# A change to a kernel

A Trainium2 kernel in raw Bass. Each change is traced through the code before it is run; then its result is given, and at the end why.

## The inputs

From the reference program:

~~~python
kernel_name = 'mk_sandwich_d1_jaxref_r4_6e304d'
~~~

The reference program's inputs, by name, type and shape:

~~~text
L0_attn_x: float32 [8, 1024, 256]
L0_attn_norm_w: float32 [256]
L0_attn_in_proj_w: float32 [256, 1024]
L0_attn_conv_w: float32 [512, 1, 4]
L0_attn_conv_b: float32 [512]
L0_attn_A_log: float32 [512, 16]
L0_attn_D: float32 [512]
L0_attn_x_proj_w: float32 [512, 33]
L0_attn_dt_proj_w: float32 [1, 512]
L0_attn_dt_proj_b: float32 [512]
L0_attn_out_proj_w: float32 [512, 256]
L0_ffn_gate_weight: float32 [16, 256]
L0_ffn_e_bias: float32 [16]
L0_ffn_gate_proj: float32 [16, 128, 256]
L0_ffn_up_proj: float32 [16, 128, 256]
L0_ffn_down_proj: float32 [16, 256, 128]
~~~

## The kernel

This version passes the check below. Parts that the changes do not touch are left out, as marked.

~~~python
from contextlib import ExitStack
import numpy as np
import concourse.bass as bass
from concourse import mybir
F32 = mybir.dt.float32
I32 = mybir.dt.int32
ALU = mybir.AluOpType
ACT = mybir.ActivationFunctionType
AX = mybir.AxisListType
P = 128
BATCH, SEQ, DM = (8, 1024, 256)
DI, NS, TAPS = (512, 16, 4)
NE, NG, DE, TOPK, TOPG = (16, 4, 128, 4, 2)
CH = 512
TB = CH // P
KM = DM // P
MT = DI // P
HALVES = SEQ // CH
NC = BATCH * HALVES
SG = 4
CB = P // SG
NSIG = NS // SG
NBETA = P // CB
GPC = MT * NSIG
NGRP = NC * GPC
HIST = TAPS - 1
NH, NTH, NWD = (3, 4, 4)
DVE_CONV = (0, 1)
PE_CONV = (2, 3)
MOFF = 10
LATE2 = GPC - MOFF
LN_EPS, RMS_EPS = (1e-05, 1e-06)
RSQRT_MAGIC = float(1597463007)
RSQRT_K = 0.375 ** 0.5
assert NSIG == 4 and NBETA == 4 and MT == 4 and NE == GPC and KM == 2 and TB == 4
FILLS = ['b2', 'k2', 'r0', 'r1', 'b3', 'k3', 'z0', 'xp', 'x0', 'x1', 'rt', 'db', 'ct', 'z1', 'z2', 'z3', 'xT0', 'xT1', 'b0', 'b1']
E_FILLS = ('xT0', 'xT1', 'b0', 'b1')
FIRST_FILLS = ['b2', 'b3', 'k2', 'k3', 'z0', 'xp', 'db', 'z1', 'z2', 'z3', 'xT0', 'xT1', 'b0', 'b1']
P_FILLS = ('r0', 'r1', 'x0', 'x1', 'rt', 'ct')
FREED_BY = dict(xT0='xT0', xT1='xT1', b0='tap0', b1='tap1', b2='raw2', b3='raw3', k2='tap2', k3='tap3', z0='z0', z1='z1', z2='z2', z3='z3', xp='xd', db='dt', r0='rev0', r1='rev1', x0='x2T0', x1='x2T1', rt='ex', ct='cmT')
def in_e(p):
    return 0 <= p + 2 < NC
def in_f(p):
    return 0 <= p + 1 < NC
def in_p(p):
    return 0 <= p - 1 < NC
def fills_of(p):
    if p == -1:
        return FIRST_FILLS
    return [f for f in FILLS if (in_e(p) if f in E_FILLS else in_p(p) if f in P_FILLS else in_f(p))]
FILL_NO = {pf: k for k, pf in enumerate([(p, f) for p in range(-2, NC + 1) for f in fills_of(p)])}
FILL_AT = {k: pf for pf, k in FILL_NO.items()}
NFP = 5
def bank_no(p, f):
    return FILL_NO[p, f] % NFP if p < 0 else 0
def rsqrt_names(tag):
    return [f'{tag}_{s}' for s in ('guess', 'a0', 't0', 'q0', 'y0', 'a1', 't1', 'y1')]
class Steps:
    def __init__(self, sem, names, first=None):
        self.sem, self.names, self.per, self.first = (sem, names, len(names), first or names)
        assert len(set(names)) == len(names) and set(names) == set(self.first)
    def at(self, c, name):
        return c * self.per + (self.names if c else self.first).index(name) + 1
def sandwich_kernel(nc, x, w_in, w_out, w_gu, w_dn, w_x, w_rt, cols, alog, ebias, consts, sel_dt, out):
    with ExitStack() as ctx:
        def sb(name, shape, dt=F32):
            return ctx.enter_context(nc.sbuf_tensor(name, shape, dt))
        def pb(name):
            return ctx.enter_context(nc.psum_tensor(name, [P, 512], F32))
        def sem(name):
            return ctx.enter_context(nc.semaphore(name))
        def scratch(name, shape):
            return nc.dram_tensor(name, shape, F32, kind='Internal').ap()
# ... lines 74 to 77 left out
        def tokens(t, c):
            return t.rearrange('(c b p) h -> c p b h', b=TB, p=P)[c]
        def channels(t, c):
            return t.rearrange('(c m p) t -> c p m t', m=MT, p=P)[c]
# ... lines 82 to 88 left out
        A = sb('A', [P, GPC * NBETA])
# ... lines 90 to 103 left out
        DX = sb('DX', [P, MT, CH])
# ... lines 105 to 107 left out
        R = flat[:, 0:8 * TB * NE].rearrange('p (k e) -> p k e', k=8)
        my = sb('my', [P, TB, DM])[:, :, :]
        xd_cm = sb('xd_cm', [64 + NE, CH])
        xd, cmT = (xd_cm[0:2 * NS + 1, :], xd_cm[64:64 + NE, :])
        XB = sb('XB', [P, MT, HIST + CH])
        dt = XB[:, :, HIST:HIST + CH]
        XC = sb('XC', [P, 2, MT, CH])
        SZ = sb('SZ', [P, 2, MT, CH])
        e_s = sb('e_s', [P, TB])
        n_sq = sb('n_sq', [P, 3 * TB])
        n_v = sb('n_v', [P, 4 * TB])
        n_a = sb('n_a', [P, 4 * TB])
        n_nm = sb('n_nm', [P, 4, 4 * TB])
        n_rs = sb('n_rs', [P, 4, 4 * TB])
        n_nb = sb('n_nb', [P, 4, 4 * TB])
        dtr = sb('dtr', [P, 2, NBETA, CH])
        dxr = sb('dxr', [P, 2, NBETA, CH])
        Bb = sb('Bb', [P, NSIG, CH])
        Cb = sb('Cb', [P, NSIG, CH])
        hs = sb('hs', [P, NH, NBETA, CH])
        carry = sb('carry', [P, GPC * NBETA])
        x1 = sb('x1', [P, 2, TB, DM])
        x2T = sb('x2T', [P, 2, KM, CH])
        p_s = sb('p_s', [P, TB])
        b_s = sb('b_s', [P, TB])
        p_w = sb('p_w', [P, 3, TB])
        p_nb = sb('p_nb', [P, TB])
        top8 = sb('top8', [P, TB, 8])
        comb = sb('comb', [P, TB * NE])
        picked = sb('picked', [P, TB, NE + 1])
        th = sb('th', [P, NTH, CH])
        cmb = sb('cmb', [P, 2, CH])
        z_s = sb('z_s', [P, 3, TB])
        z_w = sb('z_w', [P, 3, TB])
        z_nb = sb('z_nb', [P, TB])
        dA = [pb('dA0'), pb('dA1')]
        Y, Gp, Up, FP = (pb('Y'), pb('Gp'), pb('Up'), pb('FP'))
        MY = [pb('MY0'), pb('MY1')]
        banks = [FP, Gp, Up, MY[0], MY[1]]
        n_dve = Steps(sem('n_dve'), rsqrt_names('r') + ['nb'])
        e_act = Steps(sem('e_act'), ['sum', 'nm', 'sq', 'var', 'xr'])
        f_act = Steps(sem('f_act'), ['xT0', 'xT1', 'raw0', 'tap0', 'raw1', 'tap1', 'raw2', 'tap2', 'raw3', 'tap3', 'z0', 'silu_x', 'xd', 'dt', 'z1', 'z2', 'z3'],
            ['xT0', 'xT1', 'raw0', 'tap0', 'raw1', 'tap1', 'raw2', 'raw3', 'tap2', 'tap3', 'silu_x', 'z0', 'xd', 'dt', 'z1', 'z2', 'z3'])
        s_gate = sem('s_gate')
        f_dve = Steps(sem('f_dve'), [f'c{k}{m}' for m in DVE_CONV for k in range(HIST)] + ['hist', 'dx'])
        fp_full = sem('fp_full')
        s_u, s_dA, s_h, s_keep, s_c, s_y, y_gate = (sem(k) for k in ('s_u', 's_dA', 's_h', 's_keep', 's_c', 's_y', 'y_gate'))
        route = ['score', 'sfc', 'ps', 'hs', 'gs', 'geq', 'ggt', 'gq', 'gr', 'tmp', 'top', 'le', 'eq', 'nle', 'cs', 'ok', 'oke', 'sel', 'w', 'ws', 'wr']
        p_dve = Steps(sem('p_dve'), rsqrt_names('q') + ['Bnb'] + route)
        p_act = Steps(sem('p_act'), ['xn0', 'xn1', 'rev0', 'nm0', 'rev1', 'nm1', 'sq', 'var', 'ro', 'sq2', 'var2', 'x2', 'x2T0', 'x2T1', 'ex', 'sig', 'comb', 'cmT'])
        m_g, m_u, m_d, m_th, m_v, m_w, m_a = (sem(k) for k in ('m_g', 'm_u', 'm_d', 'm_th', 'm_v', 'm_w', 'm_a'))
        z_act = Steps(sem('z_act'), ['my', 'nm', 'sq', 'var', 'zn'])
        z_dve = Steps(sem('z_dve'), rsqrt_names('r') + ['nb'])
        ld_w, ld_w2, w_act, w_dve = (sem(k) for k in ('ld_w', 'ld_w2', 'w_act', 'w_dve'))
        ld_xin = sem('ld_xin')
        ld_x = [sem(f'ld_x{k}') for k in range(2)]
        ld_dt = [sem(f'ld_dt{k}') for k in range(2)]
        ld_dx = [sem(f'ld_dx{k}') for k in range(4)]
        ld_B = [sem(f'ld_B{s}') for s in range(NSIG)]
        ld_C = [sem(f'ld_C{s}') for s in range(NSIG)]
        ld_cm = [sem(f'ld_cm{k}') for k in range(2)]
        ld_wd = [sem(f'ld_wd{k}') for k in range(NWD)]
        st_dt, st_dx, st_xd, st_cm = (sem(k) for k in ('st_dt', 'st_dx', 'st_xd', 'st_cm'))
        st_out = [sem(f'st_out{k}') for k in range(2)]
        dt_0, dx_0, st_dt0, st_dx0 = (sem(k) for k in ('dt_0', 'dx_0', 'st_dt0', 'st_dx0'))
        x1_sum, out_sum, z_add = (sem(k) for k in ('x1_sum', 'out_sum', 'z_add'))
        block = ctx.enter_context(nc.Block())
        early = [(Cst, consts), (Cols, cols), (Win, w_in), (A, alog), (Wx, w_x), (SelDt, sel_dt)]
        late = [(Wout, w_out), (Wrt, w_rt), (Ebias, ebias), (Wgu, w_gu)]
        def bank(p, f):
            return banks[bank_no(p, f)]
        def filled(p, f):
            return FILL_NO[p, f] + 1
        slots = {GPC + MOFF + q: [q] for q in range(NC * NE)}
        last = GPC * (NC - 1) + MOFF
        for G in range(last, last + NE):
            slots[G] = []
        for e in range(NE):
            slots[last + (e // 2 if e < 2 * LATE2 else e - LATE2 + 4)].append((NC - 2) * NE + e)
        def experts_at(G):
            return slots.get(G, [])
        def groups():
            for p in range(-2, NC + 2):
                for g in range(GPC):
                    yield (p, g, p * GPC + g)
        @block.sync
        def _(sp):
            def load_weights(lot, done):
                for t, src in lot:
                    sp.dma_start(t[tuple((slice(None) for _ in src.shape))], src).then_inc(done, 16)
            def load_xin(c):
                if c > 0:
                    sp.wait_ge(fp_full, filled(c - 3, 'xT1'))
                sp.dma_start(xin[:, :, :], tokens(x, c)).then_inc(ld_xin, 16)
            def load_dt(M):
                if M == 0:
                    sp.wait_ge(st_dt0, 16)
                elif M == 1:
                    sp.wait_ge(st_dt, 16)
                elif M % MT == 0:
                    sp.wait_ge(st_dt, 16 * (M // MT + 1))
                if M >= 2:
                    sp.wait_ge(s_dA, (M - 1) * NSIG * NBETA)
                src = dt_d.rearrange('(M c b) t -> M c (b t)', b=NBETA, c=CB)[M]
                sp.dma_start(dtr[:, M % 2, :, :].rearrange('p b t -> p (b t)'), src.unsqueeze(1).broadcast_to([CB, SG, NBETA * CH])).then_inc(ld_dt[M % 2], 16)
# ... lines 213 to 223 left out
            def load_B(c, s):
                if s == 0:
                    sp.wait_ge(st_xd, 16 * (c + 1))
                if c > 0:
                    sp.wait_ge(s_u, c * GPC - NSIG + s + 1)
                src = bc_d.rearrange('(c k s g) t -> c k s g t', c=NC, k=2, s=NSIG)[c, 0, s]
                sp.dma_start(Bb[:, s, :], src.unsqueeze(0).broadcast_to([CB, SG, CH])).then_inc(ld_B[s], 16)
            def load_C(c, s):
                if c > 0:
                    sp.wait_ge(s_c, c * GPC - NSIG + s + 1)
                src = bc_d.rearrange('(c k s g) t -> c k s g t', c=NC, k=2, s=NSIG)[c, 1, s]
                sp.dma_start(Cb[:, s, :], src.unsqueeze(0).broadcast_to([CB, SG, CH])).then_inc(ld_C[s], 16)
            def load_cm(q):
                if q % NE == 0:
                    sp.wait_ge(st_cm, 16 * (q // NE + 1))
                if q >= 2:
                    sp.wait_ge(m_a, q - 1)
                sp.dma_start(cmb[:, q % 2, :], cm_d[q].partition_broadcast(P)).then_inc(ld_cm[q % 2], 16)
            def load_wd(q):
                if q >= NWD:
                    sp.wait_ge(m_d, q - NWD + 1)
                sp.dma_start(Wdn[:, q % NWD, :], w_dn[:, q % NE, :]).then_inc(ld_wd[q % NWD], 16)
# ... lines 246 to 265 left out
                load_C(0, 1)
                load_B(0, 3)
            load_xin(0)
            load_weights(early, ld_w)
            for p, g, G in groups():
                c = p + 1
                for q in experts_at(G - 1):
                    load_cm(q)
                for q in experts_at(G):
                    load_wd(q)
                if p == -1 and g == 8:
                    first_part()
                if in_f(p) and p >= 0:
                    if g == 8:
                        sp.wait_ge(f_act.sem, f_act.at(c, 'xd'))
                        sp.dma_start(bc_d.rearrange('(c r) t -> c r t', c=NC)[c], xd[0:2 * NS, :]).then_inc(st_xd, 16)
                    if g == 10:
                        sp.wait_ge(f_act.sem, f_act.at(c, 'dt'))
                        sp.dma_start(channels(dt_d, c), dt).then_inc(st_dt, 16)
                    if g == 11:
                        sp.wait_ge(f_dve.sem, f_dve.at(c, 'dx'))
                        sp.dma_start(channels(dx_d, c), DX[:, :, :]).then_inc(st_dx, 16)
                if in_p(p) and g == 10:
                    sp.wait_ge(p_act.sem, p_act.at(p - 1, 'cmT'))
                    sp.dma_start(cm_d.rearrange('(c e) t -> c e t', c=NC)[p - 1], cmT[:, :]).then_inc(st_cm, 16)
                if 0 <= p < NC:
                    M = p * MT
                    if g in (4, 8):
                        load_dt(M + g // NSIG + 1)
                        load_dx(M + g // NSIG + 1, 0)
                        load_dx(M + g // NSIG + 1, 1)
                    if g in (0, 1):
                        load_C(p, g + 2)
                if in_f(p) and p >= 0 and g >= 12:
                    load_B(c, g - 12)
                if in_p(p) and p < NC and g == 7:
                    sp.wait_ge(x1_sum, p)
                    sp.dma_start(tokens(out, p - 1), x1[:, (p - 1) % 2, :, :]).then_inc(st_out[(p - 1) % 2], 16)
                if g == 14 and p - 2 == NC - 1:
                    sp.wait_ge(z_add, 1)
                    sp.dma_start(tokens(out, NC - 1), my).then_inc(st_out[(NC - 1) % 2], 16)
                if g == 1 and 0 < p + 2 < NC:
                    load_xin(p + 2)
                if in_f(p) and p >= 0 and g == 13:
                    load_dt(c * MT)
                    load_dx(c * MT, 0)
                    load_dx(c * MT, 1)
                if in_f(p) and p >= 0 and g == 14:
                    load_C(c, 0)
                if g == 15:
                    if 0 <= p < NC:
                        if p >= 2:
                            sp.wait_ge(st_out[p % 2], 16 * (p // 2))
                            sp.wait_ge(p_act.sem, p_act.at(p - 2, 'x2'))
                        sp.dma_start(x1[:, p % 2, :, :], tokens(x, p)).then_inc(ld_x[p % 2], 16)
                    if in_f(p) and p >= 0:
                        load_C(c, 1)
                if 0 <= p < NC and g == 0:
                    load_dt(p * MT + 1)
                    load_dx(p * MT + 1, 0)
                    load_dx(p * MT + 1, 1)
                if p == 0 and g == 2:
                    load_weights(late, ld_w2)
            for k in range(2):
                sp.wait_ge(st_out[k], 16 * (NC // 2))
            sp.wait_ge(out_sum, 16 * (NC - 1))
        @block.tensor
        def _(pe):
            pe.wait_ge(ld_w, 16 * len(early))
            def bank_free(p, f):
                k = max((n for n in range(FILL_NO[p, f]) if bank_no(*FILL_AT[n]) == bank_no(p, f)), default=None)
                if k is not None:
                    p0, f0 = FILL_AT[k]
                    if f0 in P_FILLS:
                        pe.wait_ge(p_act.sem, p_act.at(p0 - 1, FREED_BY[f0]))
                    else:
                        pe.wait_ge(f_act.sem, f_act.at(p0 + (2 if f0 in E_FILLS else 1), FREED_BY[f0]))
            def e_turn(p, q):
                c = p + 2
                bank_free(p, f'xT{q}')
                if q == 0:
                    pe.wait_ge(e_act.sem, e_act.at(c, 'xr'))
                for b in range(TB):
                    mm = pe.transpose(bank(p, f'xT{q}')[:, b * P:(b + 1) * P], xin[:, b, q * P:(q + 1) * P], ident)
                mm.then_inc(fp_full, 1)
            def f_in(p, f):
                c = p + (2 if f in E_FILLS else 1)
                bank_free(p, f)
                if f == 'b0':
                    pe.wait_ge(f_act.sem, f_act.at(c, 'xT1'))
                    if c == 0:
                        pe.wait_ge(w_dve, 1)
                c0 = (int(f[1]) + (MT if f[0] == 'z' else 0)) * P
                for q in range(KM):
                    mm = pe.matmul(bank(p, f)[:, :], Win[:, q, c0:c0 + P], xT[:, q, :], start=q == 0, stop=q == KM - 1)
                mm.then_inc(fp_full, 1)
            def f_conv(p, m):
                c = p + 1
                bank_free(p, f'k{m}')
                pe.wait_ge(f_act.sem, f_act.at(c, f'raw{m}'))
                if m == PE_CONV[0] and c > 0:
                    pe.wait_ge(f_dve.sem, f_dve.at(c - 1, 'hist'))
                if m == PE_CONV[0] and c == 0:
                    pe.wait_ge(w_dve, 2)
                for k in range(TAPS):
                    mm = pe.matmul(bank(p, f'k{m}')[:, :], Kdiag[:, PE_CONV.index(m) * TAPS + k, :], XB[:, m, k:k + CH], start=k == 0, stop=k == TAPS - 1)
                mm.then_inc(fp_full, 1)
            def f_x(p):
                c = p + 1
                bank_free(p, 'xp')
                pe.wait_ge(f_act.sem, f_act.at(c, 'silu_x'))
                for m in range(MT):
                    mm = pe.matmul(bank(p, 'xp')[0:2 * NS + 1, :], Wx[:, m, :], XC[:, c % 2, m, :], start=m == 0, stop=m == MT - 1)
                mm.then_inc(fp_full, 1)
            def f_dt(p):
                c = p + 1
                bank_free(p, 'db')
                pe.wait_ge(f_act.sem, f_act.at(c, 'xd'))
                pe.matmul(bank(p, 'db')[:, :], SelDt[:, :], xd[:, :], start=True, stop=True).then_inc(fp_full, 1)
            def p_out(p, k):
                c = p - 1
                bank_free(p, f'r{k}')
                if k == 0:
                    pe.wait_ge(p_act.sem, p_act.at(c, 'xn1'))
                    pe.wait_ge(y_gate, (c + 1) * MT)
                for b in (2 * k, 2 * k + 1):
                    o = FP[:, (b % 2) * DM:(b % 2 + 1) * DM]
                    for m in range(MT):
                        pe.matmul(o, SZ[:, c % 2, m, b * P:(b + 1) * P], Wout[:, m, :], start=m == 0, stop=False)
                    mm = pe.matmul(o, ident, rn[:, b, :], start=False, stop=True)
                mm.then_inc(fp_full, 1)
            def p_turn(p, q):
                c = p - 1
                bank_free(p, f'x{q}')
                if q == 0:
                    pe.wait_ge(p_act.sem, p_act.at(c, 'x2'))
                for b in range(TB):
                    mm = pe.transpose(FP[:, b * P:(b + 1) * P], rn[:, b, q * P:(q + 1) * P], ident)
                mm.then_inc(fp_full, 1)
            def p_route(p):
                c = p - 1
                bank_free(p, 'rt')
                pe.wait_ge(p_act.sem, p_act.at(c, 'x2T1'))
                for b in range(TB):
                    for q in range(KM):
                        mm = pe.matmul(FP[:, b * NE:(b + 1) * NE], x2T[:, c % 2, q, b * P:(b + 1) * P], Wrt[:, q, :], start=q == 0, stop=q == KM - 1)
                mm.then_inc(fp_full, 1)
            def p_comb(p):
                c = p - 1
                bank_free(p, 'ct')
                pe.wait_ge(p_act.sem, p_act.at(c, 'comb'))
                for b in range(TB):
                    mm = pe.transpose(FP[0:NE, b * P:(b + 1) * P], comb[:, b * NE:(b + 1) * NE], ident)
                mm.then_inc(fp_full, 1)
            def gate(q):
                c, e = divmod(q, NE)
                if e == 0:
                    pe.wait_ge(p_act.sem, p_act.at(c, 'x2T1'))
                if q >= 1:
                    pe.wait_ge(m_v, q)
                for k in range(KM):
                    mm = pe.matmul(Gp[:, :], Wgu[:, k, e, 0:DE], x2T[:, c % 2, k, :], start=k == 0, stop=k == KM - 1)
                mm.then_inc(m_g, 1)
            def up(q):
                c, e = divmod(q, NE)
                if q >= 1:
                    pe.wait_ge(m_w, q)
                for k in range(KM):
                    mm = pe.matmul(Up[:, :], Wgu[:, k, e, DE:2 * DE], x2T[:, c % 2, k, :], start=k == 0, stop=k == KM - 1)
                mm.then_inc(m_u, 1)
            def down(q):
                c, e = divmod(q, NE)
                pe.wait_ge(m_a, q + 1)
                pe.wait_ge(ld_wd[q % NWD], 16 * (q // NWD + 1))
                if e == 0 and c > 0:
                    pe.wait_ge(z_act.sem, z_act.at(c - 1, 'my'))
                for b in range(TB):
                    mm = pe.matmul(MY[b // 2][:, (b % 2) * DM:(b % 2 + 1) * DM], th[:, q % NTH, b * P:(b + 1) * P], Wdn[:, q % NWD, :], start=e == 0 and b % 2 == 0, stop=e == NE - 1 and b % 2 == 1)
                mm.then_inc(m_d, 1)
# ... lines 445 to 453 left out
                pe.wait_ge(s_c, G + 1)
                for beta in range(NBETA):
                    mm = pe.matmul(Y[beta * CB:(beta + 1) * CB, :], sel_y, hs[:, G % NH, beta, :], start=False, stop=s == NSIG - 1, tile_position=(0, beta * CB))
                mm.then_inc(s_y, 1)
            def first_part():
                e_turn(-2, 0)
                e_turn(-2, 1)
                f_in(-2, 'b0')
                f_in(-2, 'b1')
                f_in(-1, 'b2')
                f_in(-1, 'b3')
                f_conv(-1, 2)
                f_conv(-1, 3)
                f_in(-1, 'z0')
                f_x(-1)
                f_dt(-1)
                for m in range(1, MT):
                    f_in(-1, f'z{m}')
                e_turn(-1, 0)
                e_turn(-1, 1)
                f_in(-1, 'b0')
                f_in(-1, 'b1')
            first_part()
            for p, g, G in groups():
                if p < 0:
                    continue
                F, R_ = (in_f(p), in_p(p))
                now = experts_at(G)
                if p == 1 and g == 2:
                    pe.wait_ge(ld_w2, 16 * len(late))
                if 0 <= G - 2 < NGRP:
                    add_states(G - 2)
                if now:
                    gate(now[0])
                    up(now[0])
                if F and g in (0, 4, 5, 11):
                    f_in(p, {0: 'b2', 4: 'b3', 5: 'z0', 11: 'z2'}[g])
                if F and g == 9:
                    f_dt(p)
                if F and g == 7:
                    f_x(p)
                if R_ and g in (2, 3):
                    p_out(p, g - 2)
                if R_ and g == 8:
                    p_turn(p, 1)
                if R_ and g == 10:
                    p_comb(p)
                if in_e(p) and g == 13:
                    e_turn(p, 1)
                if in_e(p) and g in (14, 15):
                    f_in(p, f'b{g - 14}')
                for q in experts_at(G - 2):
                    down(q)
                if R_ and g == 7:
                    p_turn(p, 0)
                if R_ and g == 8:
                    p_route(p)
                if F and g in (0, 4):
                    f_conv(p, PE_CONV[g // 4])
                if F and g in (10, 11):
                    f_in(p, {10: 'z1', 11: 'z3'}[g])
                if in_e(p) and g == 12:
                    e_turn(p, 0)
                if len(now) == 2:
                    gate(now[1])
                    up(now[1])
        @block.scalar
        def _(act):
            def decay(h):
                G, beta = divmod(h, NBETA)
                M = G // NSIG
                if h % (NSIG * NBETA) == 0:
                    act.wait_ge(ld_dt[M % 2], 16 * (M // 2 + 1))
                if h >= 2:
                    act.wait_ge(s_h, h - 1)
                k = h % (GPC * NBETA)
                act.activation(dA[h % 2][:, :], dtr[:, M % 2, beta, :], ACT.Exp, scale=A[:, k:k + 1]).then_inc(s_dA, 1)
            def tanh(q):
                act.wait_ge(m_g, q + 1)
                if q >= NTH:
                    act.wait_ge(m_d, q - NTH + 1)
                act.activation(th[:, q % NTH, :], Gp[:, :], ACT.Tanh, scale=0.5).then_inc(m_th, 1)
            def squares(x, sq, nm, waste):
                for b in range(TB):
                    ins = act.activation(waste[b], x[:, b, :], ACT.Square, bias=nm[:, b:b + 1], accum_out=sq[:, b:b + 1])
                return ins
            def variance(v, sq):
                return act.activation(v, sq, ACT.Copy, scale=1.0 / DM, bias=LN_EPS)
            dx_half = [flat[:, (TB + b) * DM:(TB + b + 1) * DM] for b in range(TB)]
            xb_half = [XB[:, b // 2, HIST + b % 2 * DM:HIST + (b % 2 + 1) * DM] for b in range(TB)]
            def e_sums(c):
                act.wait_ge(ld_xin, 16 * (c + 1))
                for b in range(TB):
                    ins = act.activation(xin[:, b, :], xin[:, b, :], ACT.Copy, accum_out=e_s[:, b:b + 1])
                ins.then_inc(e_act.sem, 1)
            def e_squares(c):
                if c >= 2:
                    act.wait_ge(st_dx, 16 * min(c - 1, NC))
                act.wait_ge(e_act.sem, e_act.at(c, 'sum'))
                act.activation(n_nm[:, c % 4, 0:2 * TB].rearrange('p (k b) -> p k b', k=2), e_s[:, :].unsqueeze(1).broadcast_to([P, 2, TB]), ACT.Copy, scale=-1.0 / DM).then_inc(e_act.sem, 1)
                act.wait_ge(e_act.sem, e_act.at(c, 'nm'))
                squares(xin, n_sq[:, 0:TB], n_nm[:, c % 4, TB:2 * TB], dx_half).then_inc(e_act.sem, 1)
                act.wait_ge(e_act.sem, e_act.at(c, 'sq'))
                act.activation(n_v[:, 0:TB], n_sq[:, 0:TB], ACT.Copy, scale=(1.0 + RMS_EPS) / DM, bias=LN_EPS * RMS_EPS)
                variance(n_v[:, TB:2 * TB], n_sq[:, 0:TB]).then_inc(e_act.sem, 1)
            def e_norm(c):
                act.wait_ge(n_dve.sem, n_dve.at(c, 'nb'))
                for b in range(TB):
                    ins = act.activation(xin[:, b, :], xin[:, b, :], ACT.Identity, scale=n_rs[:, c % 4, b:b + 1], bias=n_nb[:, c % 4, b:b + 1])
                ins.then_inc(e_act.sem, 1)
            def e_xT(p, q):
                act.wait_ge(fp_full, filled(p, f'xT{q}'))
                act.activation(xT[:, q, :], bank(p, f'xT{q}')[:, :], ACT.Copy).then_inc(f_act.sem, 1)
            def f_b(p, m):
                c = p + (2 if m in DVE_CONV else 1)
                act.wait_ge(fp_full, filled(p, f'b{m}'))
                if m == 0 and c > 0:
                    act.wait_ge(f_dve.sem, f_dve.at(c - 1, 'dx'))
                    act.wait_ge(st_dt, 16 * c)
                act.activation(XB[:, m, HIST:], bank(p, f'b{m}')[:, :], ACT.Copy).then_inc(f_act.sem, 1)
                if m in DVE_CONV:
                    if c >= 2:
                        act.wait_ge(s_y, (c - 2) * GPC + m * NSIG + 1)
                    act.activation(XC[:, c % 2, m, :], bank(p, f'b{m}')[:, :], ACT.Identity, scale=conv_w[:, m, HIST:HIST + 1], bias=conv_b[:, m:m + 1]).then_inc(f_act.sem, 1)
            def f_tap(p, m):
                c = p + 1
                act.wait_ge(fp_full, filled(p, f'k{m}'))
                if c >= 2:
                    act.wait_ge(s_y, (c - 2) * GPC + m * NSIG + 1)
                act.activation(XC[:, c % 2, m, :], bank(p, f'k{m}')[:, :], ACT.Identity, bias=conv_b[:, m:m + 1]).then_inc(f_act.sem, 1)
            def f_z(p, m):
                c = p + 1
                act.wait_ge(fp_full, filled(p, f'z{m}'))
                act.activation(SZ[:, c % 2, m, :], bank(p, f'z{m}')[:, :], ACT.Copy).then_inc(f_act.sem, 1)
            def f_silu(p):
                c = p + 1
                act.wait_ge(f_dve.sem, f_dve.at(c, f'c{HIST - 1}{DVE_CONV[-1]}'))
                act.wait_ge(f_act.sem, f_act.at(c, f'tap{PE_CONV[-1]}'))
                act.activation(XC[:, c % 2, :, :], XC[:, c % 2, :, :], ACT.Silu).then_inc(f_act.sem, 1)
            def f_silu_z(p):
                c = p + 1
                act.wait_ge(f_act.sem, f_act.at(c, 'z3'))
                act.activation(SZ[:, c % 2, :, :], SZ[:, c % 2, :, :], ACT.Silu).then_inc(s_gate, 1)
            def f_xd(p):
                c = p + 1
                act.wait_ge(fp_full, filled(p, 'xp'))
                if c > 0:
                    act.wait_ge(st_xd, 16 * c)
                act.activation(xd[:, :], bank(p, 'xp')[0:2 * NS + 1, :], ACT.Copy).then_inc(f_act.sem, 1)
            def f_softplus(p):
                c = p + 1
                act.wait_ge(fp_full, filled(p, 'db'))
                act.wait_ge(f_dve.sem, f_dve.at(c, 'hist'))
                for m in range(MT):
                    ins = act.activation(dt[:, m, :], bank(p, 'db')[:, :], ACT.Softplus, scale=dt_w[:, m:m + 1], bias=dt_b[:, m:m + 1])
                    if c == 0 and m == 0:
                        ins.then_inc(dt_0, 1)
                ins.then_inc(f_act.sem, 1)
            def keep_ends(G):
                k = G % GPC * NBETA
                act.wait_ge(s_h, (G + 1) * NBETA)
                act.activation(carry[:, k:k + NBETA], hs[:, G % NH, :, CH - 1], ACT.Copy).then_inc(s_keep, 1)
            def p_xn(p, k):
                c = p - 1
                if k == 0:
                    act.wait_ge(ld_x[c % 2], 16 * (c // 2 + 1))
                    act.wait_ge(n_dve.sem, n_dve.at(c, 'nb'))
                    act.wait_ge(st_dx, 16 * min(p + 1, NC))
                for b in (2 * k, 2 * k + 1):
                    ins = act.activation(rn[:, b, :], x1[:, c % 2, b, :], ACT.Identity, scale=n_rs[:, c % 4, TB + b:TB + b + 1], bias=n_nb[:, c % 4, TB + b:TB + b + 1])
                ins.then_inc(p_act.sem, 1)
            def p_rev(p, k):
                act.wait_ge(fp_full, filled(p, f'r{k}'))
                for b in (2 * k, 2 * k + 1):
                    ins = act.activation(rn[:, b, :], FP[:, b % 2 * DM:(b % 2 + 1) * DM], ACT.Copy, accum_out=p_s[:, b:b + 1])
                ins.then_inc(p_act.sem, 1)
            def p_squares(p, k):
                c = p - 1
                act.wait_ge(p_act.sem, p_act.at(c, f'rev{k}'))
                nm = n_nm[:, (p + 2) % 4, 2 * TB:3 * TB]
                act.activation(nm[:, 2 * k:2 * k + 2], p_s[:, 2 * k:2 * k + 2], ACT.Copy, scale=-1.0 / DM).then_inc(p_act.sem, 1)
                act.wait_ge(e_act.sem, e_act.at(min(p + 2, NC - 1), 'sq'))
                act.wait_ge(p_act.sem, p_act.at(c, f'nm{k}'))
                for b in (2 * k, 2 * k + 1):
                    ins = act.activation(dx_half[b], rn[:, b, :], ACT.Square, bias=nm[:, b:b + 1], accum_out=n_sq[:, TB + b:TB + b + 1])
                if k == 1:
                    ins.then_inc(p_act.sem, 1)
                    act.wait_ge(p_act.sem, p_act.at(c, 'sq'))
                    variance(n_v[:, 2 * TB:3 * TB], n_sq[:, TB:2 * TB]).then_inc(p_act.sem, 1)
            def p_squares2(p):
                act.wait_ge(x1_sum, p)
                squares(x1[:, (p - 1) % 2, :, :], b_s, n_nm[:, (p - 1) % 4, TB:2 * TB], dx_half).then_inc(p_act.sem, 1)
                act.wait_ge(p_act.sem, p_act.at(p - 1, 'sq2'))
                variance(p_w[:, 0, :], b_s[:, :]).then_inc(p_act.sem, 1)
            def p_ro(p):
                c = p - 1
                act.wait_ge(n_dve.sem, n_dve.at(p + 2, 'nb'))
                for b in range(TB):
                    ins = act.activation(rn[:, b, :], rn[:, b, :], ACT.Identity, scale=n_rs[:, (p + 2) % 4, 2 * TB + b:2 * TB + b + 1], bias=n_nb[:, (p + 2) % 4, 2 * TB + b:2 * TB + b + 1])
                ins.then_inc(p_act.sem, 1)
            def p_x2(p):
                c = p - 1
                act.wait_ge(p_dve.sem, p_dve.at(c, 'Bnb'))
                for b in range(TB):
                    ins = act.activation(rn[:, b, :], x1[:, c % 2, b, :], ACT.Identity, scale=p_w[:, 1, b:b + 1], bias=p_nb[:, b:b + 1])
                ins.then_inc(p_act.sem, 1)
            def p_x2T(p, k):
                c = p - 1
                act.wait_ge(fp_full, filled(p, f'x{k}'))
                if k == 0 and c >= 2:
                    act.wait_ge(m_u, (c - 1) * NE)
                act.activation(x2T[:, c % 2, k, :], FP[:, :], ACT.Copy).then_inc(p_act.sem, 1)
            def p_sig(p):
                c = p - 1
                act.wait_ge(fp_full, filled(p, 'rt'))
                act.activation(R[:, 0, :], FP[:, 0:TB * NE], ACT.Exp, scale=-1.0).then_inc(p_act.sem, 1)
                act.wait_ge(p_act.sem, p_act.at(c, 'ex'))
                act.activation(R[:, 0, :], R[:, 0, :], ACT.Copy, bias=1.0).then_inc(p_act.sem, 1)
            def p_comb(p):
                c = p - 1
                act.wait_ge(p_dve.sem, p_dve.at(c, 'wr'))
                if c > 0:
                    act.wait_ge(fp_full, filled(p - 1, 'ct'))
                for b in range(TB):
                    ins = act.activation(comb[:, b * NE:(b + 1) * NE], picked[:, b, 0:NE], ACT.Copy, scale=R[:, 7, 2 * TB + b:2 * TB + b + 1])
                ins.then_inc(p_act.sem, 1)
            def p_cmT(p):
                act.wait_ge(fp_full, filled(p, 'ct'))
                if p >= 2:
                    act.wait_ge(st_cm, 16 * (p - 1))
                act.activation(cmT[:, :], FP[0:NE, :], ACT.Copy, scale=0.5).then_inc(p_act.sem, 1)
            def z_my(c):
                p = c + 2
                act.wait_ge(m_d, (c + 1) * NE)
                if c > 0:
                    act.wait_ge(out_sum, 16 * c)
                for b in range(TB):
                    ins = act.activation(my[:, b, :], MY[b // 2][:, b % 2 * DM:(b % 2 + 1) * DM], ACT.Copy, accum_out=z_s[:, 0, b:b + 1])
                ins.then_inc(z_act.sem, 1)
            def z_squares(c):
                if c < NC - 2:
                    act.wait_ge(st_dx, 16 * min(c + 4, NC))
                    nm, sq, waste, v = (n_nm[:, (c + 5) % 4, 3 * TB:], n_sq[:, 2 * TB:], dx_half, n_v[:, 3 * TB:])
                else:
                    act.wait_ge(st_dt, 16 * NC)
                    act.wait_ge(f_dve.sem, f_dve.at(NC - 1, 'dx'))
                    nm, sq, waste, v = (z_s[:, 2, :], z_s[:, 1, :], xb_half, z_w[:, 0, :])
                act.wait_ge(z_act.sem, z_act.at(c, 'my'))
                act.activation(nm, z_s[:, 0, :], ACT.Copy, scale=-1.0 / DM).then_inc(z_act.sem, 1)
                act.wait_ge(z_act.sem, z_act.at(c, 'nm'))
                squares(my, sq, nm, waste).then_inc(z_act.sem, 1)
                act.wait_ge(z_act.sem, z_act.at(c, 'sq'))
                variance(v, sq).then_inc(z_act.sem, 1)
            def z_norm(c):
                if c < NC - 2:
                    act.wait_ge(n_dve.sem, n_dve.at(c + 5, 'nb'))
                    rs, nb = (t[:, (c + 5) % 4, 3 * TB:] for t in (n_rs, n_nb))
                else:
                    act.wait_ge(z_dve.sem, z_dve.at(c - (NC - 2), 'nb'))
                    rs, nb = (z_w[:, 1, :], z_nb)
                for b in range(TB):
                    ins = act.activation(my[:, b, :], my[:, b, :], ACT.Identity, scale=rs[:, b:b + 1], bias=nb[:, b:b + 1])
                ins.then_inc(z_act.sem, 1)
            def first_part():
                e_sums(0)
                e_squares(0)
                act.wait_ge(ld_w, 16 * len(early))
                act.activation(A[:, :], A[:, :], ACT.Exp).then_inc(w_act, 1)
                e_norm(0)
                e_xT(-2, 0)
                e_xT(-2, 1)
                f_b(-2, 0)
                f_b(-2, 1)
                f_b(-1, 2)
                f_b(-1, 3)
                e_sums(1)
                e_squares(1)
                act.activation(comb[:, 0:1], Cols[:, 0:1], ACT.Silu)
                f_tap(-1, 2)
                f_tap(-1, 3)
                f_silu(-1)
                e_norm(1)
                f_z(-1, 0)
                act.activation(comb[:, 1:2], Cols[:, 0:1], ACT.Softplus)
                f_xd(-1)
                f_softplus(-1)
                for m in range(1, MT):
                    f_z(-1, m)
                f_silu_z(-1)
                act.wait_ge(w_dve, 3)
                decay(0)
                decay(1)
                e_xT(-1, 0)
                e_xT(-1, 1)
            first_part()
            for p, g, G in groups():
                if p < 0:
                    continue
                F, R_ = (in_f(p), in_p(p))
                if 0 <= p < NC:
                    decay(G * NBETA + 2)
                    decay(G * NBETA + 3)
                if len(experts_at(G - 1)) == 2:
                    tanh(experts_at(G - 1)[1])
                if R_ and g in (3, 4):
                    p_rev(p, g - 3)
                if R_ and g == 4:
                    p_squares(p, 1)
                if R_ and g == 8:
                    p_x2T(p, 0)
                if R_ and g == 9:
                    p_sig(p)
                if F and g == 5:
                    f_tap(p, PE_CONV[1])
                if F and g in (11, 12):
                    f_z(p, {11: 1, 12: 3}[g])
                if R_ and g == 7:
                    p_x2(p)
                if in_e(p) and g == 13:
                    e_xT(p, 1)
                if 0 <= p + 2 < NC and g == 3:
                    e_squares(p + 2)
                if g == 15 and 0 <= p - 2 < NC - 2:
                    z_squares(p - 2)
                if g == 5 and 0 <= p - 3 < NC - 2:
                    z_norm(p - 3)
                if g == 12 and NC - 2 <= p - 2 < NC:
                    z_squares(p - 2)
                if 0 <= G + 1 < NGRP:
                    decay((G + 1) * NBETA)
                    decay((G + 1) * NBETA + 1)
                if experts_at(G):
                    tanh(experts_at(G)[0])
                if 0 <= p < NC and p % HALVES < HALVES - 1:
                    keep_ends(G)
                if p == 0 and g == 0:
                    f_b(-1, 0)
                    f_b(-1, 1)
                if F and g in (0, 4):
                    f_b(p, 2 + g // 4)
                if F and g == 1:
                    f_tap(p, PE_CONV[0])
                if R_ and g in (0, 1):
                    p_xn(p, g)
                if 0 <= p + 2 < NC and g == 2:
                    e_sums(p + 2)
                if R_ and g == 3:
                    p_squares(p, 0)
                if R_ and g == 5:
                    p_squares2(p)
                if R_ and g == 4:
                    p_ro(p)
                if F and g == 5:
                    f_z(p, 0)
                if F and g == 6:
                    f_silu(p)
                if F and g == 7:
                    f_xd(p)
                if R_ and g == 8:
                    p_x2T(p, 1)
                if in_e(p) and g == 8:
                    e_norm(p + 2)
                if F and g == 9:
                    f_softplus(p)
                if R_ and g == 9:
                    p_comb(p)
                if R_ and g == 10:
                    p_cmT(p)
                if F and g == 11:
                    f_z(p, 2)
                if g == 11 and 0 <= p - 2 < NC:
                    z_my(p - 2)
                if g == 12 and NC - 2 <= p - 2 < NC:
                    z_norm(p - 2)
                if in_e(p) and g == 12:
                    e_xT(p, 0)
                if F and g == 13:
                    f_silu_z(p)
                if in_e(p) and g in (14, 15):
                    f_b(p, g - 14)
        @block.gpsimd
        def _(pool):
            def weigh(q):
                pool.wait_ge(m_w, q + 1)
                pool.wait_ge(ld_cm[q % 2], 16 * (q // 2 + 1))
                pool.tensor_tensor(th[:, q % NTH, :], th[:, q % NTH, :], cmb[:, q % 2, :], ALU.mult).then_inc(m_a, 1)
            def add_out(c):
                pool.wait_ge(z_act.sem, z_act.at(c, 'zn'))
                pool.wait_ge(st_out[c % 2], 16 * (c // 2 + 1))
                pool.dma_start(tokens(out, c), my, accum_op=ALU.add).then_inc(out_sum, 16)
            def read_out(G):
                c, m, s = (G // GPC, G // NSIG % MT, G % NSIG)
                if m == 0:
                    pool.wait_ge(ld_C[s], 16 * (c + 1))
                if c % HALVES < HALVES - 1:
                    pool.wait_ge(s_keep, c // HALVES * GPC + G % GPC + 1)
                else:
                    pool.wait_ge(s_h, (G + 1) * NBETA)
                pool.tensor_tensor(hs[:, G % NH, :, :], hs[:, G % NH, :, :], Cb[:, s, :].unsqueeze(1).broadcast_to([P, NBETA, CH]), ALU.mult).then_inc(s_c, 1)
            for p, g, G in groups():
                if g == 10 and 0 <= p - 3 < NC - 2:
                    add_out(p - 3)
                if g == 13 and p - 2 == NC - 2:
                    add_out(p - 2)
                if 0 <= G < NGRP:
                    pool.wait_ge(s_u, G + 1)
                for q in experts_at(G - 2):
                    weigh(q)
                if 0 <= G - 1 < NGRP:
                    read_out(G - 1)
        @block.vector
        def _(dve):
            def prepare():
                dve.wait_ge(ld_w, 16 * len(early))
                for q in range(KM):
                    ins = dve.tensor_scalar(Win[:, q, :], Win[:, q, :], norm_w[:, q:q + 1], None, ALU.mult)
                ins.then_inc(w_dve, 1)
                for m in range(MT):
                    dve.tensor_scalar(Ddiag[:, m, :], to_y, d_col[:, m:m + 1], None, ALU.mult)
# ... lines 873 to 881 left out
                def done(name):
                    dve.wait_ge(steps.sem, steps.at(c, f'{tag}_{name}'))
# ... lines 884 to 899 left out
            def norms(p):
                i = p + 2
                E, R_, Z = (i < NC, in_p(p), 0 <= p - 3 < NC - 2)
                c0, c1 = (0 if E else 2 * TB, (4 if Z else 3 if R_ else 2) * TB)
                if E:
                    dve.wait_ge(e_act.sem, e_act.at(i, 'var'))
                if Z:
                    dve.wait_ge(z_act.sem, z_act.at(p - 3, 'var'))
                if R_:
                    dve.wait_ge(p_act.sem, p_act.at(p - 1, 'var'))
                newton(n_dve, i, 'r', n_v[:, c0:c1], n_rs[:, i % 4, c0:c1], n_a[:, c0:c1])
                dve.tensor_tensor(n_nb[:, i % 4, c0:c1], n_nm[:, i % 4, c0:c1], n_rs[:, i % 4, c0:c1], ALU.mult).then_inc(n_dve.sem, 1)
# ... lines 912 to 921 left out
            def keep_history(p):
                c = p + 1
                dve.wait_ge(f_dve.sem, f_dve.at(c, f'c{HIST - 1}{DVE_CONV[-1]}'))
                dve.wait_ge(fp_full, filled(p, f'k{PE_CONV[-1]}'))
                if c % HALVES < HALVES - 1:
                    dve.tensor_scalar(XB[:, :, 0:HIST], XB[:, :, CH:CH + HIST], 1.0, None, ALU.mult).then_inc(f_dve.sem, 1)
                else:
                    dve.memset(XB[:, :, 0:HIST], 0.0).then_inc(f_dve.sem, 1)
            def f_dx(p):
# ... lines 931 to 935 left out
                if in_p(p):
                    dve.wait_ge(p_act.sem, p_act.at(p - 1, 'comb'))
                if c == 0:
                    dve.tensor_tensor(DX[:, 1:, :], dt[:, 1:, :], XC[:, 0, 1:, :], ALU.mult).then_inc(f_dve.sem, 1)
# ... lines 940 to 964 left out
            def y_out(G):
                c, m = (G // GPC, G // NSIG % MT)
                dve.wait_ge(s_y, G + 1)
                if m == 0:
                    dve.wait_ge(s_gate, c + 1)
                dve.tensor_tensor(SZ[:, c % 2, m, :], Y[:, :], SZ[:, c % 2, m, :], ALU.mult).then_inc(y_gate, 1)
            def p_scale2(p):
                c = p - 1
                dve.wait_ge(p_act.sem, p_act.at(c, 'var2'))
                newton(p_dve, c, 'q', p_w[:, 0, :], p_w[:, 1, :], p_w[:, 2, :])
                dve.tensor_tensor(p_nb[:, :], n_nm[:, c % 4, TB:2 * TB], p_w[:, 1, :], ALU.mult).then_inc(p_dve.sem, 1)
            NGB = TB * NG
# ... lines 977 to 993 left out
            def route_groups(p):
                c = p - 1
                def done(name):
                    dve.wait_ge(p_dve.sem, p_dve.at(c, name))
                dve.wait_ge(p_act.sem, p_act.at(c, 'sig'))
                dve.reciprocal(score, den).then_inc(p_dve.sem, 1)
                done('score')
# ... lines 1001 to 1019 left out
                def done(name):
                    dve.wait_ge(p_dve.sem, p_dve.at(c, name))
# ... lines 1022 to 1043 left out
            def expert_gate(q):
                dve.wait_ge(m_th, q + 1)
                dve.scalar_tensor_tensor(out=th[:, q % NTH, :], in0=th[:, q % NTH, :], scalar=1.0, in1=Gp[:, :], op0=ALU.add, op1=ALU.mult).then_inc(m_v, 1)
            def expert_up(q):
                dve.wait_ge(m_u, q + 1)
                dve.wait_ge(m_v, q + 1)
                dve.tensor_tensor(th[:, q % NTH, :], Up[:, :], th[:, q % NTH, :], ALU.mult).then_inc(m_w, 1)
            def z_scale(c):
                k = c - (NC - 2)
                dve.wait_ge(z_act.sem, z_act.at(c, 'var'))
                newton(z_dve, k, 'r', z_w[:, 0, :], z_w[:, 1, :], z_w[:, 2, :])
                dve.tensor_tensor(z_nb[:, :], z_s[:, 2, :], z_w[:, 1, :], ALU.mult).then_inc(z_dve.sem, 1)
            def add_x1(c):
                dve.wait_ge(p_act.sem, p_act.at(c, 'ro'))
                dve.wait_ge(ld_x[c % 2], 16 * (c // 2 + 1))
                dve.tensor_tensor(x1[:, c % 2, :, :], rn, x1[:, c % 2, :, :], ALU.add).then_inc(x1_sum, 1)
            def last_out():
                dve.wait_ge(z_act.sem, z_act.at(NC - 1, 'zn'))
                dve.tensor_tensor(my, my, x1[:, (NC - 1) % 2, :, :], ALU.add).then_inc(z_add, 1)
            for p, g, G in groups():
                F, R_ = (in_f(p), in_p(p))
                S = 0 <= p < NC
# ... lines 1066 to 1083 left out
                if F and g in (2, 3):
                    conv(p, g - 2)
                if g == 4 and (R_ or 0 <= p + 2 < NC):
                    norms(p)
                    if p == -2:
                        prepare()
                if R_ and g == 5:
                    add_x1(p - 1)
                if R_ and g == 6:
                    p_scale2(p)
                if R_ and g == 9:
                    route_groups(p)
                    route_experts(p)
# ... lines 1097 to 1108 left out
def kernel(**inputs):
# ... lines 1110 to 1126 left out
    not_first = np.tile((np.arange(NE) > 0).astype(np.float32), TB).reshape(1, -1)
    sel_dt = np.zeros((2 * NS + 1, P), np.float32)
    sel_dt[2 * NS] = 1.0
    arrays = dict(x=np.ascontiguousarray(g['attn_x'].reshape(BATCH * SEQ, DM)), w_in=tiles(w_in), w_out=tiles(w_out), w_gu=tiles(np.concatenate([gate, up], axis=2)), w_dn=np.ascontiguousarray(g['ffn_down_proj'].transpose(2, 0, 1)), w_x=tiles(g['attn_x_proj_w'][:, order]), w_rt=tiles(np.ascontiguousarray(g['ffn_gate_weight'].T)), cols=np.concatenate([conv, col(g['attn_conv_b']), col(g['attn_dt_proj_w']), col(g['attn_dt_proj_b']), col(g['attn_D']), tiles(g['attn_norm_w'].reshape(DM, 1))[:, :, 0]], axis=1), alog=alog, ebias=np.broadcast_to(np.tile(g['ffn_e_bias'], TB), (P, TB * NE)), consts=np.concatenate([eye, np.repeat(np.eye(CB, dtype=np.float32), SG, axis=0), np.broadcast_to(before_g, (P, NG * NG)), np.broadcast_to(not_first, (P, TB * NE)), eye[:, y_order]], axis=1), sel_dt=sel_dt)
    nc = bacc.Bacc('TRN2', target_bir_lowering=False, num_devices=1, dynamic_dma_scratch_size=2048)
    feed, args = ({}, [])
    for name, a in arrays.items():
        a = np.ascontiguousarray(a)
        feed[f'in_{name}'] = a
        args.append(nc.dram_tensor(f'in_{name}', a.shape, mybir.dt.from_np(a.dtype), kind='ExternalInput').ap())
    o = nc.dram_tensor('out_0', (BATCH * SEQ, DM), F32, kind='ExternalOutput').ap()
# ... lines 1138 to 1141 left out
~~~

## The check

Each version is built for the chip and then run in the instruction-level simulator with its race detector on. The run must end, and the outputs must be finite and agree with the reference within bounds. A version can fail by a data race, a semaphore race, a deadlock, NaN or inf, wrong values, a read of memory that it has not written, or a refusal by the build. The simulator fills memory that was never written with NaN and refuses most reads of bytes that still belong to an earlier tile.

## Change 1, to the kernel above

~~~diff
--- before.py
+++ after.py
@@ -304,7 +304,7 @@
                 if g == 14 and p - 2 == NC - 1:
                     sp.wait_ge(z_add, 1)
                     sp.dma_start(tokens(out, NC - 1), my).then_inc(st_out[(NC - 1) % 2], 16)
-                if g == 1 and 0 < p + 2 < NC:
+                if g == 0 and 0 < p + 2 < NC:
                     load_xin(p + 2)
                 if in_f(p) and p >= 0 and g == 13:
                     load_dt(c * MT)
@@ -492,18 +492,20 @@
                     f_dt(p)
                 if F and g == 7:
                     f_x(p)
-                if R_ and g in (2, 3):
-                    p_out(p, g - 2)
+                if R_ and g == 2:
+                    p_out(p, 0)
                 if R_ and g == 8:
                     p_turn(p, 1)
                 if R_ and g == 10:
                     p_comb(p)
                 if in_e(p) and g == 13:
-                    e_turn(p, 1)
+                    e_turn(p, 0)
                 if in_e(p) and g in (14, 15):
                     f_in(p, f'b{g - 14}')
                 for q in experts_at(G - 2):
                     down(q)
+                if R_ and g == 2:
+                    p_out(p, 1)
                 if R_ and g == 7:
                     p_turn(p, 0)
                 if R_ and g == 8:
@@ -512,8 +514,8 @@
                     f_conv(p, PE_CONV[g // 4])
                 if F and g in (10, 11):
                     f_in(p, {10: 'z1', 11: 'z3'}[g])
-                if in_e(p) and g == 12:
-                    e_turn(p, 0)
+                if in_e(p) and g == 13:
+                    e_turn(p, 1)
                 if len(now) == 2:
                     gate(now[1])
                     up(now[1])
@@ -632,7 +634,6 @@
                 act.wait_ge(p_act.sem, p_act.at(c, f'rev{k}'))
                 nm = n_nm[:, (p + 2) % 4, 2 * TB:3 * TB]
                 act.activation(nm[:, 2 * k:2 * k + 2], p_s[:, 2 * k:2 * k + 2], ACT.Copy, scale=-1.0 / DM).then_inc(p_act.sem, 1)
-                act.wait_ge(e_act.sem, e_act.at(min(p + 2, NC - 1), 'sq'))
                 act.wait_ge(p_act.sem, p_act.at(c, f'nm{k}'))
                 for b in (2 * k, 2 * k + 1):
                     ins = act.activation(dx_half[b], rn[:, b, :], ACT.Square, bias=nm[:, b:b + 1], accum_out=n_sq[:, TB + b:TB + b + 1])
@@ -755,10 +756,10 @@
                     decay(G * NBETA + 3)
                 if len(experts_at(G - 1)) == 2:
                     tanh(experts_at(G - 1)[1])
-                if R_ and g in (3, 4):
-                    p_rev(p, g - 3)
-                if R_ and g == 4:
-                    p_squares(p, 1)
+                if R_ and g == 1:
+                    p_xn(p, 1)
+                if R_ and g == 3:
+                    p_rev(p, 1)
                 if R_ and g == 8:
                     p_x2T(p, 0)
                 if R_ and g == 9:
@@ -769,12 +770,8 @@
                     f_z(p, {11: 1, 12: 3}[g])
                 if R_ and g == 7:
                     p_x2(p)
-                if in_e(p) and g == 13:
+                if in_e(p) and g == 14:
                     e_xT(p, 1)
-                if 0 <= p + 2 < NC and g == 3:
-                    e_squares(p + 2)
-                if g == 15 and 0 <= p - 2 < NC - 2:
-                    z_squares(p - 2)
                 if g == 5 and 0 <= p - 3 < NC - 2:
                     z_norm(p - 3)
                 if g == 12 and NC - 2 <= p - 2 < NC:
@@ -793,12 +790,19 @@
                     f_b(p, 2 + g // 4)
                 if F and g == 1:
                     f_tap(p, PE_CONV[0])
-                if R_ and g in (0, 1):
-                    p_xn(p, g)
-                if 0 <= p + 2 < NC and g == 2:
+                if R_ and g == 0:
+                    p_xn(p, 0)
+                if 0 <= p + 2 < NC and g == 1:
                     e_sums(p + 2)
+                if R_ and g == 2:
+                    p_rev(p, 0)
+                if g == 2 and 1 <= p < NC:
+                    f_silu_z(p - 1)
                 if R_ and g == 3:
                     p_squares(p, 0)
+                    p_squares(p, 1)
+                if 0 <= p + 2 < NC and g == 3:
+                    e_squares(p + 2)
                 if R_ and g == 5:
                     p_squares2(p)
                 if R_ and g == 4:
@@ -825,10 +829,10 @@
                     z_my(p - 2)
                 if g == 12 and NC - 2 <= p - 2 < NC:
                     z_norm(p - 2)
-                if in_e(p) and g == 12:
+                if g == 12 and 0 <= p - 2 < NC - 2:
+                    z_squares(p - 2)
+                if in_e(p) and g == 13:
                     e_xT(p, 0)
-                if F and g == 13:
-                    f_silu_z(p)
                 if in_e(p) and g in (14, 15):
                     f_b(p, g - 14)
         @block.gpsimd
~~~

### Trace

1. The hunks, in order.
- SP: `load_xin(p + 2)` moves from g == 1 to g == 0. Touches `xin`, `ld_xin`, `fp_full`.
- PE: `p_out(p, 0)` and `p_out(p, 1)` are both at g == 2, the second after the `down` calls. `e_turn` 0 and 1 are both at g == 13. Touches bank FP and `fp_full`.
- ACT `p_squares`: the wait on `e_act` 'sq' is removed. Touches `dx_half`.
- ACT: `p_xn(p, 1)` is early in g == 1 and `p_rev(p, 1)` early in g == 3. `e_xT(p, 1)` is at g == 14.
- ACT: `p_xn(p, 0)` stays late in g == 0, `e_sums` goes to g == 1, `p_rev(p, 0)` late in g == 2. `f_silu_z(p - 1)` is at g == 2, for 1 <= p < NC. Both `p_squares` calls are late in g == 3, then `e_squares`.
- ACT: `z_squares` goes from g == 15 to late g == 12, and `e_xT(p, 0)` to g == 13.
The `Steps` name lists are not edited.

2. `load_xin` at g == 0. For p = 0 it waits `filled(-1, 'xT1')`, the last read of `xin` for chunk 1, issued in PE's first part. For p = 3 it waits `filled(2, 'xT1')`, issued at PE p = 2, g = 13. Does that transpose depend on anything SP issues after this point? It needs `e_norm(p + 1)` and the bank; both come from loads issued earlier. At p = 5 the load is chunk 7, the last. `e_sums(p + 2)` at ACT g = 1 waits `16 * (c + 1)` on `ld_xin`, so the earlier read is covered by its own wait.

3. PE fill order. `FILLS` requires b2, k2, r0, r1, b3, k3, z0, xp, x0, x1, rt, db, ct, z1, z2, z3, xT0, xT1, b0, b1. PE now issues: g0 b2, k2; g2 r0, r1; g4 b3, k3; g5 z0; g7 xp, x0; g8 x1, rt; g9 db; g10 ct, z1; g11 z2, z3; g13 xT0, xT1; g14 b0; g15 b1. The sequence is intact, so the values of `filled` hold.

4. Can r1 or xT1 deadlock? At p = 1, g = 2, r1 needs 'rev0', which ACT issues late in its g = 2. Before it ACT runs `decay` for the next group and `tanh(experts_at(G)[0])`, whose `gate` PE issued before p_out. `p_rev(p, 0)` needs r0, and r0 needs `y_gate >= 4p`. Group 16p-1 is accumulated by `add_states(G - 2)` at PE g = 1. The issue slot of `y_out` in DVE is among left-out lines; the decays it could stand behind, up to the second of g = 3, are already issued. At g = 13, xT1 needs f_act 'xT0', issued late in ACT g = 13, again after the decays and after `keep_ends`, which needs only scans of that group. In period 8, `gate(now[1])` follows r1 on PE, yet ACT takes `tanh(now[1])` only in the following group. No cycle is printed.

5. f_act increments. ACT order is xT0 (g13), xT1 (g14 early), raw0, tap0 (g14 late), raw1, tap1 (g15), raw2 (g0), tap2 (g1), raw3 (g4), tap3, z0 (g5), silu_x, xd, dt, z1, z2, z3. That equals the `f_act` list position by position.

6. `f_silu_z`. First part gives s_gate = 1 for chunk 0. Then p = 1 handles chunk 1, and p = 7 handles chunk 7, so s_gate ends at 8 as required. `y_out` with m == 0 for chunk p waits `s_gate >= p + 1`. Its first group is 16p; `add_states` for it is at PE g = 2 and `y_out` waits `s_y`. If DVE arrives early it waits for ACT's late g = 2 slot. Could ACT be behind DVE there? `p_rev(p, 0)` precedes it and needs y_gate of chunk p-1 only, whose groups come earlier in DVE order. The half written is `SZ[p % 2]`, while `p_out(p, ...)` reads `SZ[(p - 1) % 2]`; disjoint.

7. `z_squares` at g == 12. For p = 2 it waits `st_dx >= 16 * 4`, the store of chunk 3, issued by SP at g == 11 of that period. The DVE slot of `f_dx` is left out, so only its known waits (comb at ACT g = 9, dt at g = 9) can be checked, and those are earlier. z_act order remains my (g11), nm, sq, var (g12), zn (g5 of the next period). `n_v[3*TB:]` was last read by `norms(p)`, and ACT has waited for `n_dve` at `p + 2` in `p_ro`.

8. The removed e_act wait. Which writes to `dx_half` did it separate? Formerly e_squares came first. Now `p_squares(p, 1)` ends by waiting p_act 'sq' before `variance`, and e_squares follows it. As ScalarE is strict FIFO, that wait lies behind both p_squares halves. The store of DX is covered by `p_xn(p, 0)` waiting `st_dx >= 16 * min(p + 1, NC)`. The removal itself is harmless provided 'sq' is the right count; that depends on the p_act numbering.

9. p_act numbering. The list starts xn0 = 1, xn1 = 2, rev0 = 3, nm0 = 4, rev1 = 5, nm1 = 6, sq = 7, var = 8. At p = 1 (c = 0) ACT now issues:
- g0: p_xn 0, count 1
- g1: p_xn 1, count 2
- g2: p_rev 0, count 3
- g3 early: p_rev 1, count 4
- g3 late, `p_squares(p, 0)`: nm write, count 5
- `p_squares(p, 1)`: nm write, count 6; squares, 7; variance, 8.
So rev1 and nm0 have exchanged places while their numbers have not.

10. Which waits are harmed? In `p_squares(1, 0)`, `wait_ge(p_act.sem, p_act.at(c, 'rev0'))` asks for 3, fine. Then the activation writes `nm[:, 0:2]`, reaching 5 on completion. Next, `wait_ge(p_act.sem, p_act.at(c, f'nm{k}'))` asks for 4, which rev1 alone provides. The Square for b = 0 then reads `bias=nm[:, 0:1]` with its producer the immediately preceding ACT instruction and no effective wait. Does another wait cover it? The removed line stood between them, and it concerned e_act only. Nothing else is between.

11. Does queue order save it? The Trainium skill's VectorE page says a same-engine read-after-write needs a semaphore, and reports ScalarE reading a just-written accumulator output stale when it is the next op's `scale`. A per-partition bias written by the preceding op is the same kind of dependency. The original placed a self-wait there for this purpose.

12. Other p_act users. PE's b3 waits 'rev1' = 5, now reached by the nm write after rev1; late but safe and not circular. `p_squares(1, 1)` waits 5, then 6 for nm1, which is exact. 'sq' = 7 and 'var' = 8 are exact. From 'ro' on all counts agree. The defect repeats for p = 2 through 8, always in half 0.

13. Weighing. Fill order, f_act order, s_gate and the moved DMA are closed; z_squares rests partly on an unseen slot. The unordered write and read of `nm[:, 0:2]` at p = 1, g = 3 holds on every schedule, since count 4 is reached before the nm write ends. No deadlock comes earlier, because counts only shift by one within the pair. All increments come from ACT in order, so the symptom is a memory access nothing orders rather than a semaphore race. The forecast is a data race reported on `n_nm` between two ScalarE activations.

Verdict before the run: it fails with a data race (chance of passing: 5 in 100).

### Result

The version failed with a data race.

~~~text
RaceCondition: Single-core race (core 0)
READ(n_nm) without proper synchronization with prior op WRITE(n_nm) which is Activation instruction #209, but this READ is only synchronized with Activation instructions through #206.
Prior Instruction I-8737 : ACT Activation wait:S[p_act]>=3 out=[dt.float32@n_nm_set+56:[[64, 128], [1, 2]]] in=[dt.float32@p_s_set:[[4, 128], [1, 2]], 0, -0.00390625, 0] func=ActivationFunctionType.Copy  update:S[p_act]++1
Current Instruction I-8739 : ACT Activation wait:S[p_act]>=4 out=[dt.float32@DX_set+1024:[[2048, 128], [1, 256]], dt.float32@n_sq_set+4:[[12, 128], [1, 1]]] in=[dt.float32@DX_set:[[2048, 128], [1, 256]], dt.float32@n_nm_set+56:[[64, 128], [1, 1]], 1, 0] func=ActivationFunctionType.Square 
~~~

## Trying a fix

Steps 9 and 10 found this fault: I-8737 writes `n_nm` as the fifth `p_act` increment, while I-8739 reads it after `wait:S[p_act]>=4`, the listed number of 'nm0'. The name list must follow the issue order, with 'rev1' 4 and 'nm0' 5.

~~~diff
--- before.py
+++ after.py
@@ -155,5 +155,5 @@
         route = ['score', 'sfc', 'ps', 'hs', 'gs', 'geq', 'ggt', 'gq', 'gr', 'tmp', 'top', 'le', 'eq', 'nle', 'cs', 'ok', 'oke', 'sel', 'w', 'ws', 'wr']
         p_dve = Steps(sem('p_dve'), rsqrt_names('q') + ['Bnb'] + route)
-        p_act = Steps(sem('p_act'), ['xn0', 'xn1', 'rev0', 'nm0', 'rev1', 'nm1', 'sq', 'var', 'ro', 'sq2', 'var2', 'x2', 'x2T0', 'x2T1', 'ex', 'sig', 'comb', 'cmT'])
+        p_act = Steps(sem('p_act'), ['xn0', 'xn1', 'rev0', 'rev1', 'nm0', 'nm1', 'sq', 'var', 'ro', 'sq2', 'var2', 'x2', 'x2T0', 'x2T1', 'ex', 'sig', 'comb', 'cmT'])
         m_g, m_u, m_d, m_th, m_v, m_w, m_a = (sem(k) for k in ('m_g', 'm_u', 'm_d', 'm_th', 'm_v', 'm_w', 'm_a'))
         z_act = Steps(sem('z_act'), ['my', 'nm', 'sq', 'var', 'zn'])
~~~

The first Square of half 0 then waits for 5, which only the completed `nm` write supplies. Half 1 waits for 4 and then 6, and bank FP is freed for b3 at 4, when 'rev1' has read it. All other numbers stay. The remaining risk is a fault hidden so far in later periods, above all the earlier `z_squares`, whose wait on `st_dx` rests on a left-out slot of `f_dx`. That risk is modest. Chance of passing: 87 in 100.

The patched version passed the check.

The run confirms that the patched version passes the whole check, though it was not run on a chip. The patch cures the fault: the self-wait now names the increment of the `nm` write. It gives up none of the change, adds no wait and leaves the issue order alone. The passing run covers the moved `z_squares`, and no run tested that hunk alone.

## Why change 1 failed

The deciding rule is that a ScalarE write read by the next ScalarE compute instruction needs, between the two, a semaphore wait that cannot pass before the write has completed, or an explicit drain. The need for a semaphore comes from the Trainium skill's VectorE page, and the race report applies the rule. In the passing kernel `p_squares(p, 0)` was issued before `p_rev(p, 1)`, so the listed number of 'nm0' was the count that its write reached. The skill gives stale reads measured on trn2 for an accumulator output used as the next `scale`; a `bias` operand is the same kind, so a chip is likely harmed (not run).

The trace in hindsight. Steps 9 and 10 decided it and hold: the recount of `p_act`, and the wait that 'rev1' alone satisfies.

Step 4 is false in "In period 8, `gate(now[1])` follows r1 on PE": `NC` is 16, so the slots holding two experts are G = 250 to 255, period 15 at g = 10 to 15. Period 8 holds one expert per group, G = 130 included.

The trace also counts chunks as if `NC` were 8, while `NC = BATCH * HALVES` is 16. In step 2 the last load is chunk 15, at p = 13, not chunk 7 at p = 5. In step 6 the last `f_silu_z` is for chunk 15, at p = 15, and s_gate ends at 16. In step 12 the defect repeats for p = 2 through 16. None of these alters the verdict.

Steps 4 and 7 rested partly on left-out DVE slots. The patched version keeps the moved fills, `f_silu_z`, `z_squares` and the removal of the `e_act` wait, so the simulator accepts them together. Nothing about them on a chip was run.

To carry over. When instructions that increment one counting semaphore are reordered on their engine, renumber the increments in the new issue order and compare each with the name list the waits use, above all for a self-wait before a per-partition bias or scale read.
